# A change to a kernel

A Trainium2 kernel in raw Bass. Each change is traced through the code before it is run; then its result is given, and at the end why.

## The inputs

From the reference program:

~~~python
kernel_name = 'mk_recurrent_d2_jaxref_r4_be57a7'
~~~

The reference program's inputs, by name, type and shape:

~~~text
L0_attn_x: float32 [2, 2048, 256]
L0_attn_Wq: float32 [256, 256]
L0_attn_Wk: float32 [256, 256]
L0_attn_Wv: float32 [256, 256]
L0_attn_Wo: float32 [256, 256]
L0_ffn_router_w: float32 [256, 8]
L0_ffn_w1: float32 [8, 256, 1024]
L0_ffn_w2: float32 [8, 1024, 256]
L1_attn_W_qkv: float32 [256, 3072]
L1_attn_W_out: float32 [1024, 256]
L1_ffn_Wr: float32 [8, 256]
L1_ffn_We: float32 [8, 256, 256]
~~~

## The kernel

This version passes the check below. Parts that the changes do not touch are left out, as marked.

~~~python
from contextlib import ExitStack
import concourse.bass as bass
from concourse import mybir
F32 = mybir.dt.float32
BF16 = mybir.dt.bfloat16
F32R = mybir.dt.float32r
U32 = mybir.dt.uint32
I32 = mybir.dt.int32
ALU = mybir.AluOpType
ACT = mybir.ActivationFunctionType
X = mybir.AxisListType.X
P = 128
B, S, D = 2, 2048, 256
T = B * S
NT = T // P
CH = 512
TC = CH // P
NC = T // CH
KD = D // P
E = 8
H = 16
EPS = 1e-5
NEG = -1e30
FAR = 1e30
HIGHEST = 3.0e38
HD = D // H
# ... lines 27 to 30 left out
GH = 4
# ... lines 32 to 36 left out
PARTS = ((0, 0), (0, 1), (1, 0))
DH = 64
J = H * DH
# ... lines 40 to 50 left out
class Chain:
    def __init__(self, eng, sem):
        self.eng, self.sem, self.base, self.k = eng, sem, 0, 0
    def link(self, ins):
        self.k += 1
        ins.then_inc(self.sem, 1)
        self.eng.wait_ge(self.sem, self.base + self.k)
# ... lines 58 to 60 left out
    def sb(self, name, shape, dt=F32):
        return self.ctx.enter_context(self.nc.sbuf_tensor(self.prefix + name, shape, dt))
# ... lines 63 to 66 left out
def build_constants(nc, keep):
    with ExitStack() as ctx:
        st = Stage(nc, ctx, "c_")
# ... lines 70 to 72 left out
        def _(pool):
            ch = Chain(pool, pool_step)
            ch.link(pool.memset(keep["identity"][:, :], 0.0))
            ch.link(pool.affine_select(out=keep["identity"][:, :], in_=keep["identity"][:, :], compare_op=ALU.not_equal,
                                       fill=1.0, base=0, pattern=[[-1, P]], channel_multiplier=1))
            ch.link(pool.tensor_copy(keep["identity16"][:, :], keep["identity"][:, :]))
            ch.link(pool.memset(keep["ones16"][:, :], 1.0))
            ch.link(pool.affine_select(out=keep["before16"][:, :], in_=keep["ones16"][:, :], compare_op=ALU.is_gt,
                                       fill=0.0, base=0, pattern=[[1, P]], channel_multiplier=-1))
            ch.link(pool.memset(keep["zero16"][:, :], 0.0))
            ch.link(pool.affine_select(out=keep["mask_qk"][:, :], in_=keep["zero16"][:, :], compare_op=ALU.is_ge,
                                       fill=NEG, base=0, pattern=[[-1, P]], channel_multiplier=1))
            ch.link(pool.iota(keep["expert"][:, :, :], pattern=[[1, E], [0, NT]], base=0, channel_multiplier=0,
                              allow_small_or_imprecise_dtypes=True))
            ch.link(pool.iota(keep["expert8"][:, :, :], pattern=[[1, E], [0, NT]], base=E, channel_multiplier=0,
                              allow_small_or_imprecise_dtypes=True))
            for name, span in (("running0", NT), ("running1", NT // B)):
# ... lines 90 to 92 left out
def first_max(vec, ch, keep, logits, out_max, equal, first, onehot):
    ch.link(vec.tensor_reduce(out_max, logits.rearrange("p e t -> p t e"), X, ALU.max))
    ch.link(vec.tensor_tensor(equal, logits, out_max.unsqueeze(1).to_broadcast([P, E, NT]), ALU.is_equal))
    ch.link(vec.scalar_tensor_tensor(out=equal, in0=equal, scalar=-float(E), in1=keep["expert8"][:, :, :],
                                     op0=ALU.mult, op1=ALU.add))
    ch.link(vec.tensor_reduce(first, equal.rearrange("p e t -> p t e"), X, ALU.min))
    ch.link(vec.tensor_tensor(onehot, keep["expert"][:, :, :], first.unsqueeze(1).to_broadcast([P, E, NT]), ALU.is_equal))
def places(vec, ch, keep, running, tile_before, tile_total, total, scanned, place):
# ... lines 101 to 104 left out
    ch.link(vec.tensor_tensor(scanned, scanned, total, ALU.subtract))
# ... lines 106 to 119 left out
def low_part(eng, low, src, high):
    return eng.tensor_tensor(low, src, high.bitcast(F32), ALU.subtract)
# ... lines 122 to 125 left out
    for _ in range(3):
        ch.link(vec.scalar_tensor_tensor(out=half, in0=out, scalar=-0.5, in1=out, op0=ALU.mult, op1=ALU.mult))
        ch.link(vec.tensor_tensor(half, half, value, ALU.mult))
        ch.link(vec.scalar_tensor_tensor(out=out, in0=half, scalar=1.5, in1=out, op0=ALU.add, op1=ALU.mult))
ROOT_STEPS = 12
NORM_STEPS = ROOT_STEPS + 3
def layer_norm(vec, ch, src, dst, stats, mv, var, half, rstd, spare, before_write):
    for t in range(TC):
        ins = vec.bn_stats(stats[:, t, :], src[:, t, :])
# ... lines 135 to 137 left out
        ins = vec.bn_aggr(mv[:, t, :], stats[:, t, :])
# ... lines 139 to 142 left out
    for t in range(TC):
        ins = vec.tensor_scalar(dst[:, t, :], src[:, t, :], mv[:, t, 0:1], rstd[:, t:t + 1], ALU.subtract, ALU.mult)
    return ins
def stage_project(nc, io, keep, dram, early):
    with ExitStack() as ctx:
        st = Stage(nc, ctx, "p_")
# ... lines 149 to 165 left out
        pst = [st.ps(f"pst{k}", [P, CH]) for k in range(KD)]
# ... lines 167 to 192 left out
        def _(sp):
# ... lines 194 to 198 left out
            for n, name in enumerate(("wq", "wk")):
# ... lines 200 to 221 left out
            for c in range(NC - 4, NC):
# ... lines 223 to 225 left out
                if c == NC // B + 1:
                    for u in range(2):
                        for m in range(4):
                            sp.wait_ge(parts_stored[u][m], 16 * NC // B // 2)
                        sp.wait_ge(v_stored[u], 16 * NC // B // 2)
# ... lines 231 to 236 left out
        def _(vec):
            vec.memset(keep["zero"][:, :], 0.0)
            ch = Chain(vec, dve_step)
            def split_weights():
                vec.wait_ge(weights_landed, 64)
                for n, (hi, lo, src) in enumerate(((wqk_r[0][:, :, :, :], wqk_r[1][:, :, :, :], wqk[:, :, :, :]),
# ... lines 243 to 246 left out
            def normalise(c, n, u):
# ... lines 248 to 251 left out
                ch.base, ch.k = NORM_STEPS * c, 0
                layer_norm(vec, ch, xin[:, u, :, :], xn[:, u, :, :], stats[:, u, :, :], mv[:, u, :, :], var[:, u, :],
                           half[:, u, :], rstd[:, u, :], spare[:, :], before_write).then_inc(xn_ready, 1)
            def front(c, n, u):
                vec.wait_ge(high_ready, c + 1)
                wait(vec, v_ready, TC * ago(c))
                for k in range(KD):
                    ins = vec.tensor_tensor(xnt[u][1][:, k, :], pst[k][:, :], xnt[u][0][:, k, :].bitcast(F32), ALU.subtract)
# ... lines 260 to 262 left out
            def back(c, n, u):
                def rest_of(m):
                    wait(vec, parts_ready, 4 * (c - 1) + m + 1)
                    vec.wait_ge(first_part, 4 * c + m + 1)
                    vec.scalar_tensor_tensor(out=rest[:, m, :], in0=psq[m][:, :], scalar=HD ** -0.5 if m < 2 else 1.0,
                                             in1=parts[:, u, m, 0, :], op0=ALU.mult, op1=ALU.subtract).then_inc(rest_ready, 1)
                def third(m):
                    vec.wait_ge(second_part, 4 * c + m + 1)
                    vec.tensor_tensor(parts[:, u, m, 2, :], rest[:, m, :], parts[:, u, m, 1, :], ALU.subtract
# ... lines 272 to 280 left out
        def _(act):
            def front(c, n, u):
                act.wait_ge(turned, c + 1)
                wait(act, v_ready, TC * ago(c))
                act.copy(xnt[u][0][:, 0, :], pst[0][:, :])
                act.copy(xnt[u][0][:, 1, :], pst[1][:, :]).then_inc(high_ready, 1)
            def back(c, n, u):
                def first(m):
# ... lines 289 to 292 left out
                def second(m):
                    act.wait_ge(rest_ready, 4 * c + m + 1)
                    act.copy(parts[:, u, m, 1, :], rest[:, m, :]).then_inc(second_part, 1)
                def take_v(t):
# ... lines 297 to 299 left out
                    act.copy(vout[:, u, t, :], psv[t % 2][:, 0:D])
                    act.copy(logits[:, :, bass.ds(c * TC + t, 1)].rearrange("p e t -> p (e t)"),
                             psv[t % 2][:, D:D + E]).then_inc(v_copied, 1)
                for m in range(4):
                    first(m)
# ... lines 305 to 310 left out
        def _(pe):
            def product(bank, stationary, moving):
                pairs = [(k, a, b) for k in range(KD) for a, b in ((0, 0), (1, 0), (0, 1))]
                for n, (k, a, b) in enumerate(pairs):
                    ins = pe.matmul(bank, stationary(a, k), moving(b, k), start=(n == 0), stop=(n == len(pairs) - 1))
                return ins
            def front(c, n, u):
                pe.wait_ge(xn_ready, c + 1)
                wait(pe, xnt_ready, c)
                for t in range(TC):
                    for k in range(KD):
                        ins = pe.transpose(pst[k][:, t * P:(t + 1) * P], xn[:, u, t, k * P:(k + 1) * P],
# ... lines 323 to 343 left out
def attention_plan():
# ... lines 345 to 359 left out
    for g in range(GROUPS):
        for n, u in enumerate(maxima):
# ... lines 362 to 368 left out
        at = done / total
# ... lines 370 to 387 left out
    for n, (g, c, j) in enumerate(pairs):
# ... lines 389 to 409 left out
RING = 3
def load_group(eng, dram, qa, kb, rows, g, qk_signal, v_signal):
    first, u = (g // 2) * GH * HD, g % 2
    for r, part in enumerate(PARTS_K):
        eng.dma_start(kb[u][r * HD:(r + 1) * HD, :, :],
                      dram["qk_parts"][1, part, first:first + GH * HD, u * S:(u + 1) * S]
                      .rearrange("(h d) n -> d h n", d=HD)).then_inc(qk_signal, 16)
    for r, part in enumerate(PARTS_Q):
        for h in range(GH):
            eng.dma_start(qa[u][r * HD:(r + 1) * HD, :, h, :],
                          dram["qk_parts"][0, part, first + h * HD:first + (h + 1) * HD, u * S:(u + 1) * S]
                          .rearrange("d (c n) -> d c n", n=CH)).then_inc(qk_signal, 16)
    eng.dma_start(rows[u][:, :, :], dram["v"][u * S:(u + 1) * S, first:first + GH * HD].rearrange("(j p) d -> p j d", p=P)
                  ).then_inc(v_signal, 16)
PARTS_Q, PARTS_K = (0, 0, 1, 1, 0, 2), (0, 1, 0, 1, 2, 0)
class EarlyGroup:
    def __init__(self, nc, ctx):
        st = Stage(nc, ctx, "g_")
# ... lines 428 to 431 left out
        self.logits = st.sb("logits", [P, E, NT])
        self.qk_landed, self.v_landed = st.sem("qk_landed"), st.sem("v_landed")
        self.set_up = st.sem("set_up")
def stage_attention(nc, io, keep, dram, early):
# ... lines 436 to 442 left out
    with ExitStack() as ctx:
        st = Stage(nc, ctx, "a_")
# ... lines 445 to 448 left out
        probs = st.sb("probs", [P, 4, 2, CH])
# ... lines 450 to 454 left out
        sums = st.sb("sums", [P, CH])
# ... lines 456 to 458 left out
        top = st.sb("top", [P, NT])
        first = st.sb("first", [P, NT])
        big = {n: st.sb("r_" + n, [P, E, NT]) for n in ("equal", "onehot", "shifted", "expd", "scanned", "place")}
        onehot16 = st.sb("onehot16", [P, E, NT], BF16)
        counts = st.sb("counts", [P, 2, E, NT])
        small = st.sb("small", [P, 5, NT])
        ring = [st.ps(f"ring{k}", [P, CH]) for k in range(RING)]
        pss = [st.ps(f"pss{k}", [P, 2, CH]) for k in range(2)]
# ... lines 467 to 482 left out
        def _(pool):
# ... lines 484 to 495 left out
            for k in range(n):
                pool.dma_start(table[:, k * CH:(k + 1) * CH], keep["zero"][:, :]).then_inc(cleared, 16)
            idx = 0
            for s, r in plan:
                if s[0] == "S" and s[2:] == (QC - 1, 0, 0):
# ... lines 501 to 503 left out
                    if g in SCATTER_AT:
                        pool.wait_ge(cleared, 16 * n)
                        pool.wait_ge(slots_ready, 1)
                        for t in range(SCATTER_AT.index(g), NT, len(SCATTER_AT)):
# ... lines 508 to 511 left out
                if s[0] == "S" and s[4] % 2 == 1:
                    _, g, c, j, h = s
                    if j >= TC * c:
                        lo = (j - TC * c) * P
                        seen = probs[:, idx % 4, :, lo:lo + P]
                        pool.wait_ge(exp_done, idx + 1)
                        pool.affine_select(out=seen, in_=seen, compare_op=ALU.is_ge, fill=0.0, base=0,
                                           pattern=[[0, 2], [1, P]], channel_multiplier=-1).then_inc(future_cleared, 1)
                    idx += 1
            pool.wait_ge(scattered, 16 * NT)
# ... lines 522 to 544 left out
        def _(pe):
            def a_step(s, r):
                _, g, h, i, k = s
                keys = min(CH, (i + 1) * P - k * CH)
                diagonal = k == i // TC
                u, bank = g % 2, ring[r % RING]
                wait(pe, ring_taken, r + 1 - RING)
                ins = pe.matmul(bank[:, 0:keys], qa[u][0:QR, i // TC, h, (i % TC) * P:(i % TC + 1) * P],
                                kb[u][0:QR, h, k * CH:k * CH + keys], start=True, stop=not diagonal)
                if diagonal:
                    ins = pe.matmul(bank[:, keys - P:keys], keep["identity16"][:, :], keep["mask_qk"][:, :],
# ... lines 556 to 560 left out
            for s, r in plan:
# ... lines 562 to 573 left out
                elif s == ("RT", ROUTE_COUNT):
# ... lines 575 to 577 left out
                    pe.matmul(ring[r % RING][:, 0:E * NT], keep["before16"][:, :], oh, start=True, stop=True)
                    pe.matmul(ring[r % RING][:, E * NT:2 * E * NT], keep["ones16"][:, :], oh, start=True, stop=True
                              ).then_inc(ring_full, 1)
                elif s[0] == "S":
# ... lines 582 to 594 left out
                    ins = pe.matmul(pss[idx % 2][:, e, lo:CH], kb[u][0:MR, h, j * P:(j + 1) * P],
# ... lines 596 to 599 left out
                elif s[0] == "PV":
# ... lines 601 to 611 left out
                    for h in range(GH):
                        ins = pe.matmul(acc[32 * h:32 * h + 32, lo:CH], vg[u][:, j, h, :],
                                        probs[:, 2 * (pv % 2) + h // 2, h % 2, lo:CH],
# ... lines 615 to 627 left out
        def _(act):
# ... lines 629 to 636 left out
            for s, r in plan:
# ... lines 638 to 642 left out
                elif s[0] == "S" and s[4] % 2 == 1:
# ... lines 644 to 647 left out
                    act.activation(probs[:, idx % 4, :, lo:CH], pss[idx % 2][:, :, lo:CH], ACT.Exp).then_inc(exp_done, 1)
# ... lines 649 to 651 left out
                elif s[0] == "COPY":
# ... lines 653 to 655 left out
                    act.copy(sums[:, :], acc[:, :]).then_inc(sums_copied, 1)
# ... lines 657 to 661 left out
        def _(vec):
# ... lines 663 to 665 left out
            den, kept, chosen, clipped, slot = (small[:, k, :] for k in range(5))
            by_tile, flat = "p e t -> p t e", "p e t -> p (e t)"
            def spread(ap):
                return ap.unsqueeze(1).to_broadcast([P, E, NT])
            def route(n, r):
# ... lines 671 to 677 left out
                elif n == 3:
                    ch.link(vec.tensor_reduce(first[:, :], equal.rearrange(by_tile), X, ALU.min))
                elif n == 4:
                    ch.link(vec.tensor_tensor(onehot, keep["expert"][:, :, :], spread(first[:, :]), ALU.is_equal))
                elif n == 5:
                    vec.tensor_copy(onehot16[:, :, :], onehot).then_inc(onehot_ready, 1)
                    vec.tensor_tensor(shifted, L, spread(top[:, :]), ALU.subtract).then_inc(shifted_ready, 1)
# ... lines 685 to 692 left out
                elif n == 8:
                    ch.link(vec.tensor_tensor(scanned, scanned, total, ALU.subtract))
# ... lines 695 to 711 left out
                elif n == 17:
                    ch.link(vec.scalar_tensor_tensor(out=slot, in0=first[:, :], scalar=float(CAP0), in1=clipped,
                                                     op0=ALU.mult, op1=ALU.add))
                elif n == 18:
                    ch.link(vec.tensor_copy(keep["slot_get"][:, :], slot))
                elif n == 19:
                    ch.link(vec.scalar_tensor_tensor(out=clipped, in0=kept, scalar=-SKIP, in1=slot,
# ... lines 719 to 723 left out
            for s, r in plan:
                bank = ring[r % RING]
                if s[0] == "A":
                    _, g, h, i, k = s
                    keys = min(CH, (i + 1) * P - k * CH)
                    vec.wait_ge(ring_full, r + 1)
                    vec.tensor_reduce(best[:, i // TC, h * TC + i % TC, k:k + 1], bank[:, 0:keys], X, ALU.max
                                      ).then_inc(ring_taken, 1)
                elif s[0] == "M":
# ... lines 733 to 736 left out
                    ch.link(vec.tensor_tensor(neg_rest[:, :], neg[:, :], neg_parts[:, 0, :], ALU.subtract))
                    ch.link(vec.tensor_copy(neg_parts[:, 1, :], neg_rest[:, :]))
                    vec.tensor_tensor(neg_parts[:, 2, :], neg_rest[:, :], neg_parts[:, 1, :], ALU.subtract
                                      ).then_inc(m_split, 1)
                elif s[0] == "MT":
# ... lines 742 to 744 left out
                    vec.tensor_copy(neg_rows[:, c % 2, :], bank[0:3 * GH * TC, 0:P // 2].bitcast(BF16)).then_inc(ring_taken, 1)
                elif s[0] == "RT":
                    route(s[1], r)
                elif s[0] == "O":
                    _, g, c = s
                    vec.wait_ge(ring_full, r + 1)
                    t4 = bank[:, :].rearrange("p (t h x) -> p t h x", t=TC, h=GH)
# ... lines 752 to 756 left out
def stage_experts(nc, io, keep, dram):
    ST = CAP0 // P
    PIECES = 2 * KD
    with ExitStack() as ctx:
        st = Stage(nc, ctx, "e_")
# ... lines 762 to 770 left out
        pst = [st.ps(f"pst{k}", [P, CAP0]) for k in range(KD)]
# ... lines 772 to 788 left out
        def weight_piece(u, m):
            if m < KD:
                return w1[u][:, m, :], w1_r[u][0][:, m, :], w1_r[u][1][:, m, :]
            some = slice((m - KD) * FT // KD, (m - KD + 1) * FT // KD)
            return w2[u][:, some, :], w2_r[u][0][:, some, :], w2_r[u][1][:, some, :]
        def low_piece(eng, e, u, m, ready):
            src, high, low = weight_piece(u, m)
            eng.wait_ge(w_high, PIECES * e + m + 1)
            eng.tensor_tensor(low, src, high.bitcast(F32), ALU.subtract).then_inc(ready, 1)
# ... lines 798 to 821 left out
        def _(pe):
            def turn(e, u, landed_count):
                pe.wait_ge(landed[u], landed_count)
                wait(pe, rows_ready, e)
                for t in range(ST):
                    for k in range(KD):
                        ins = pe.transpose(pst[k][:, t * P:(t + 1) * P], rows[:, u, t, k * P:(k + 1) * P],
# ... lines 829 to 831 left out
            for e, u, i, last in experts(pe):
# ... lines 833 to 837 left out
                for f in range(FT):
                    wait(pe, gelu_ready, FT * e + f - 3)
                    pairs = [(k, a, b) for k in range(KD) for a, b in PARTS]
                    for n, (k, a, b) in enumerate(pairs):
# ... lines 842 to 846 left out
                for t in range(ST):
                    wait(pe, y_taken, ST * e + t - 1)
                    for f in range(FT):
                        if t == 0:
                            pe.wait_ge(hidden_ready, FT * e + f + 1)
                        for a, b in PARTS:
                            ins = pe.matmul(psy[t % 2][:, :], hidden[u][a][:, f, t * P:(t + 1) * P], w2_r[u][b][:, f, :],
                                            start=(f == 0 and (a, b) == PARTS[0]),
                                            stop=(f == FT - 1 and (a, b) == PARTS[-1]))
                    ins.then_inc(y_ready, 1)
        @block.scalar
        def _(act):
            def high_piece(u, m):
                src, high, _ = weight_piece(u, m)
                act.copy(high, src).then_inc(w_high, 1)
            def high_rows(e, u):
                act.wait_ge(turned, e + 1)
                wait(act, h_ready, FT * (e - 1))
                act.copy(rows_r[u][0][:, 0, :], pst[0][:, :])
                act.copy(rows_r[u][0][:, 1, :], pst[1][:, :]).then_inc(turn_high, 1)
# ... lines 867 to 869 left out
            for e, u, i, last in experts(act):
                for f in range(FT):
# ... lines 872 to 877 left out
                    act.copy(hidden[u][0][:, f, :], gelu[:, f % 4, :]).then_inc(h_high, 1)
# ... lines 879 to 888 left out
        def _(vec):
            def low_rows(e, u):
                vec.wait_ge(turn_high, e + 1)
                for k in range(KD):
                    ins = vec.tensor_tensor(rows_r[u][1][:, k, :], pst[k][:, :], rows_r[u][0][:, k, :].bitcast(F32),
                                            ALU.subtract)
# ... lines 895 to 898 left out
            for e, u, i, last in experts(vec):
                for f in range(FT):
                    vec.wait_ge(h_high, FT * e + f + 1)
                    vec.tensor_tensor(hidden[u][1][:, f, :], gelu[:, f % 4, :], hidden[u][0][:, f, :].bitcast(F32),
                                      ALU.subtract).then_inc(hidden_ready, 1)
# ... lines 904 to 910 left out
def stage_join(nc, io, keep, dram):
    with ExitStack() as ctx:
        st = Stage(nc, ctx, "j_")
# ... lines 914 to 929 left out
        logits = st.sb("logits", [P, E, NT])
        names3 = ("equal", "onehot0", "onehot1", "both", "masked", "total", "scanned", "place", "fits")
        big = {n: st.sb("r_" + n, [P, E, NT]) for n in names3}
        both16 = st.sb("both16", [P, E, NT], BF16)
        small = {n: st.sb("s_" + n, [P, NT]) for n in ("top0", "top1", "first0", "first1", "gap", "ratio", "den", "w0", "w1")}
        pst = [st.ps(f"pst{k}", [P, CH]) for k in range(KD)]
        psx = [st.ps(f"psx{k}", [P, CH]) for k in range(KD)]
        pss = [st.ps(f"pss{k}", [P, 2, D]) for k in range(2)]
        psl = st.ps("psl", [P, TC, E])
        psc = st.ps("psc", [P, 2, E * NT])
        EARLY = 6
        piece = st.sb("piece", [P, EARLY, J])
        pieces = []
        for k in range(KD):
            for n in range(3):
                at = slice(n * J, (n + 1) * J)
                pieces.append((io["w_qkv"][k * P:(k + 1) * P, at], *(keep["wqkv"][r][:, k, at] for r in range(2))))
            for n in range(E * D // J):
                es = slice(n * J // D, (n + 1) * J // D)
# ... lines 949 to 972 left out
        def _(sp):
# ... lines 974 to 983 left out
            def load_piece(m):
                into = piece[:, m % EARLY, :]
                if len(pieces[m][0].shape) == 3:
                    into = into.rearrange("p (e d) -> p e d", d=D)
                if m >= EARLY:
                    sp.wait_ge(piece_ready, m - EARLY + 1)
                sp.dma_start(into, pieces[m][0]).then_inc(piece_landed[m % EARLY], 16)
# ... lines 991 to 1025 left out
        def _(pe):
# ... lines 1027 to 1035 left out
            def front(c, n, u):
                pe.wait_ge(in_landed[u], 32 * (n + 1))
                wait(pe, ot_ready, c)
                for t in range(TC):
                    for k in range(KD):
                        ins = pe.transpose(pst[k][:, t * P:(t + 1) * P], oin[:, u, t, k * P:(k + 1) * P],
# ... lines 1042 to 1047 left out
                for t in range(TC):
                    for k in range(KD):
                        ins = pe.matmul(pss[t // 2][:, t % 2, :], ot[:, u, k, t * P:(t + 1) * P], wo[:, k, :],
# ... lines 1051 to 1068 left out
        def _(act):
            def high_piece(m):
                act.wait_ge(piece_landed[m % EARLY], 16 * (m // EARLY + 1))
                act.copy(pieces[m][1], piece[:, m % EARLY, :]).then_inc(piece_high, 1)
            def take_logits(c):
                act.wait_ge(l_ready, c + 1)
                act.copy(logits[:, :, bass.ds(c * TC, TC)].rearrange("p e t -> p t e"), psl[:, :, :]).then_inc(l_taken, 1)
            def front(c, n, u):
                act.wait_ge(o_turned, c + 1)
                wait(act, s_ready, ago(c))
                act.copy(ot[:, u, 0, :], pst[0][:, :])
                act.copy(ot[:, u, 1, :], pst[1][:, :]).then_inc(ot_ready, 1)
# ... lines 1081 to 1088 left out
            def back(c, n, u):
                act.wait_ge(x_turned, c + 1)
                wait(act, xnt_stored[u], 16 * n)
                act.copy(xnt[:, u, 0, :], psx[0][:, :])
                act.copy(xnt[:, u, 1, :], psx[1][:, :]).then_inc(xnt_ready, 1)
# ... lines 1094 to 1105 left out
        def _(vec):
            ch = Chain(vec, dve_step)
            def front(c, n, u):
                ch.base, ch.k = NORM_STEPS * c, 0
# ... lines 1110 to 1112 left out
                for k in range(2):
                    ins = vec.tensor_tensor(silu[:, u, 2 * k:2 * k + 2, :], pss[k][:, :, :], silu[:, u, 2 * k:2 * k + 2, :],
# ... lines 1115 to 1124 left out
            ch.base, ch.k = NORM_STEPS * NC, 0
# ... lines 1126 to 1131 left out
            ch.link(vec.tensor_tensor(b["both"], b["onehot0"], b["onehot1"], ALU.add))
            vec.tensor_copy(both16[:, :, :], b["both"]).then_inc(onehot_ready, 1)
            vec.tensor_tensor(s["gap"], s["top1"], s["top0"], ALU.subtract).then_inc(gap_ready, 1)
# ... lines 1135 to 1141 left out
            for w, oh in (("w0", "onehot0"), ("w1", "onehot1")):
                ch.link(vec.tensor_tensor(b[oh], b[oh], s[w].unsqueeze(1).to_broadcast([P, E, NT]), ALU.mult))
            ch.link(vec.tensor_tensor(b["both"], b["onehot0"], b["onehot1"], ALU.add))
            ch.link(vec.tensor_tensor(keep["coef"][:, :, :].rearrange("p t e -> p e t"), b["both"], b["fits"], ALU.mult))
PAIRS = H // 2
def window_steps():
# ... lines 1148 to 1151 left out
    for p in range(PAIRS):
# ... lines 1153 to 1164 left out
    if s[0] == "W":
        return "act"
    if s[0] == "E":
        return "dve"
    if s[0] == "T":
        return "act"
    return "dve"
class Uses:
    def __init__(self, kinds, ahead, steps):
        self.kinds = kinds
        self.ahead = ahead
        self.every = [s for s in steps if s[0] in kinds]
        assert len(ahead) % 2 == 0 and len(self.every) % 2 == 0
    def emptied(self, who, t):
        return sum(emptier(s) == who for s in self.ahead) + t * sum(emptier(s) == who for s in self.every)
    def filled(self, t):
        return len(self.ahead) + t * len(self.every)
    def within(self, order, n, who=None):
        mine = [s for s in order if s[0] in self.kinds][:n]
        return len([s for s in mine if who is None or emptier(s) == who])
    def index(self, order, step):
        return [s for s in order if s[0] in self.kinds].index(step)
def stage_windows(nc, io, keep, dram, out):
    steps = window_steps()
    ending_steps = [s for s in steps if s[0] != "X"]
    last_steps = [s for s in ending_steps if s[0] not in ("W", "QR", "KR", "R")]
    work = Uses(("W", "E"), [("W", n) for n in range(6)], steps)
    turns = Uses(("T", "R"), [("R", n) for n in range(4)], steps)
    with ExitStack() as ctx:
# ... lines 1194 to 1200 stand in the diff
        raw = st.sb("raw", [P, 2, J])
# ... lines 1202 to 1209 stand in the diff
        probs = st.sb("probs", [P, 4, 2, 2 * P])
        pt = st.sb("pt", [P, 2, 4, P])
        ot = st.sb("ot", [P, PAIRS, P])
        y = st.sb("y", [P, D])
        sig = st.sb("sig", [P, D])
        res = st.sb("res", [P, 2, D])
        psw = [st.ps(f"psw{k}", [P, CH]) for k in range(2)]
        pss = [st.ps(f"pss{k}", [P, 2, 2 * P]) for k in range(2)]
        pst = [st.ps(f"pst{k}", [P, 4, P]) for k in range(2)]
        pso = st.ps("pso", [P, 4, P])
        psy = st.ps("psy", [P, D])
        pool_set = st.sem("pool_set")
        x_high, x_ready, turn_high = st.sem("x_high"), st.sem("x_ready"), st.sem("turn_high")
        rope_landed = [st.sem(f"rope_landed{u}") for u in range(2)]
        xt_landed = [st.sem(f"xt_landed{u}") for u in range(2)]
        x1_landed = [st.sem(f"x1_landed{u}") for u in range(2)]
        work_ready, s_ready, t_ready = st.sem("work_ready"), st.sem("s_ready"), st.sem("t_ready")
        work_taken = {w: st.sem("work_taken_" + w) for w in ("act", "dve")}
        turn_taken = {w: st.sem("turn_taken_" + w) for w in ("act", "dve")}
        top_ready, exp_ready, inv_ready, p_ready = (st.sem("top_ready"), st.sem("exp_ready"), st.sem("inv_ready"),
                                                    st.sem("p_ready"))
        pv_done, ot_ready, y_ready, out_ready = st.sem("pv_done"), st.sem("ot_ready"), st.sem("y_ready"), st.sem("out_ready")
        q_rotated, k_rotated = st.sem("q_rotated"), st.sem("k_rotated")
        sig_ready, res_step = st.sem("sig_ready"), st.sem("res_step")
        stored = [st.sem(f"stored{u}") for u in range(2)]
        dve_step, pool_step = st.sem("dve_step"), st.sem("pool_step")
        keys_cleared = st.sem("keys_cleared")
        block = ctx.enter_context(nc.Block())
        out_rows = out.rearrange("b s d -> (b s) d")
        def tiles(eng):
# ... lines 1240 to 1247 stand in the diff
        def rotary(eng, r, n, table):
            src = raw[:, r, :]
            cos, sin, minus_sin = (rope[:, table, k, :] for k in range(3))
            if n < 2:
                return eng.tensor_tensor(heads(crossed[:, r, :])[:, :, n, :], heads(src)[:, :, 1 - n, :],
                                         (minus_sin, sin)[n].unsqueeze(1).to_broadcast(wide), ALU.mult)
            half = slice((n % 2) * J // 2, (n % 2 + 1) * J // 2)
            if n < 4:
                return eng.tensor_tensor(rot[:, r, half].rearrange("p (h x) -> p h x", x=DH // 2),
                                         src[:, half].rearrange("p (h x) -> p h x", x=DH // 2),
                                         cos.unsqueeze(1).to_broadcast([P, H, DH // 2]), ALU.mult)
            return eng.tensor_tensor(rot[:, r, half], rot[:, r, half], crossed[:, r, half], ALU.add)
        @block.sync
        def _(sp):
            def load_x(at, u):
                sp.dma_start(xnt[:, u, :, :], dram["xnt1"][:, :, bass.ds(at, P)].rearrange("k p n -> p k n")
                             ).then_inc(xt_landed[u], 16)
            def load_rope(at, u):
                sp.dma_start(rope[:, u, :, :], io["rope"][bass.ds(at, P), :, :]).then_inc(rope_landed[u], 16)
            for u in range(2):
                load_x(u * P, u)
                load_rope(u * P, u)
            for t, u, i, order in tiles(sp):
                at = snap(sp, t * P)
                if not (isinstance(t, int) and t >= NT - 2):
                    ahead = snap(sp, (t + 2) * P)
                    sp.wait_ge(x_ready, t + 1)
                    load_x(ahead, u)
                    sp.wait_ge(q_rotated, t + 1)
                    sp.wait_ge(k_rotated, t + 1)
                    load_rope(ahead, u)
                sp.wait_ge(out_ready, t + 1)
                sp.dma_start(out_rows[bass.ds(at, P), :], res[:, u, :]).then_inc(stored[u], 16)
            for u in range(2):
                sp.wait_ge(stored[u], 16 * (NT // 2))
        @block.gpsimd
        def _(pool):
            ch = Chain(pool, pool_step)
            def low_rows(tile, u):
                pool.wait_ge(x_high, tile + 1)
                pool.tensor_tensor(xr[1][:, u, :, :], xnt[:, u, :, :], xr[0][:, u, :, :].bitcast(F32), ALU.subtract
                                   ).then_inc(x_ready, 1)
            def rotate(n, t, taken, table, landed):
                if n == 0:
                    pool.wait_ge(rope_landed[table], landed)
                    wait(pool, work_taken["act"], taken)
                    wait(pool, t_ready, turns.filled(t))
                    wait(pool, k_rotated, t + 1)
                ins = rotary(pool, 1, n, table)
                if n < 5:
                    ch.link(ins)
# ... lines 1299 to 1310 stand in the diff
            for n in range(6):
                rotate(n, -1, 4, 0, 16)
            start = ch.k
            for t, u, i, order in tiles(pool):
                ch.base, ch.k = start + t * 5, 0
                for s in order:
                    if s[0] == "N":
                        p = s[1]
                        wait(pool, inv_ready, PAIRS * t + p + 1)
                        pool.tensor_tensor(probs[:, p % 4, :, :], probs[:, p % 4, :, :],
                                           inv[:, :, p:p + 1].to_broadcast([P, 2, 2 * P]), ALU.mult).then_inc(p_ready, 1)
                    elif s[0] == "KR":
                        rotate(s[1], t, work.emptied("act", t) + 4, 1 - u, 16 * (i + 1 + u))
                    elif s[0] == "X":
                        low_rows(t + 2, u)
        @block.tensor
        def _(pe):
            def bank_free(use, taken, order, t, n):
                if n < 2:
                    for who in ("act", "dve"):
                        wait(pe, taken[who], use.emptied(who, t))
                else:
                    before = [s for s in order if s[0] in use.kinds][n - 2]
                    who = emptier(before)
                    wait(pe, taken[who], use.emptied(who, t) + use.within(order, n - 1, who))
            def widths(bank, src, moving):
                pairs = [(k, a, b) for k in range(KD) for a, b in PARTS]
                for m, (k, a, b) in enumerate(pairs):
                    ins = pe.matmul(psw[bank][:, :], xr[a][:, src, k, :], moving(b, k),
                                    start=(m == 0), stop=(m == len(pairs) - 1))
                return ins
            def project(n, bank, src):
                widths(bank, src, lambda r, k: wqkv[r][:, k, n * CH:(n + 1) * CH]).then_inc(work_ready, 1)
            def turn(n, bank, tile):
                pe.wait_ge(q_rotated if n < 2 else k_rotated, tile + 1)
                for j in range(4):
                    pair = 4 * (n % 2) + j
                    ins = pe.transpose(pst[bank][:, j, :], rot[:, n // 2, pair * P:(pair + 1) * P], keep["identity"][:, :])
                ins.then_inc(t_ready, 1)
            pe.wait_ge(x_ready, 1)
            for n in range(6):
                wait(pe, work_taken["act"], n - 1)
                project(n, n % 2, 0)
            for n in range(4):
                if n >= 2:
                    pe.wait_ge(turn_taken["dve"], n - 1)
                turn(n, n % 2, 0)
            pe.wait_ge(pool_set, 1)
            for t, u, i, order in tiles(pe):
                w = r = 0
                for s in order:
                    if s[0] == "S":
                        p = s[1]
                        if p == 0:
# ... lines 1365 to 1375 stand in the diff
                        if s[1] == 0:
                            pe.wait_ge(x_ready, t + 2)
                        project(s[1], w % 2, 1 - u)
                        w += 1
                    elif s[0] == "E":
                        bank_free(work, work_taken, order, t, w)
                        widths(w % 2, u, lambda r, k: we[r][:, k, 2 * s[1]:2 * s[1] + 2, :]).then_inc(work_ready, 1)
                        w += 1
                    elif s[0] == "T":
                        p = s[1]
# ... lines 1386 to 1393 stand in the diff
                    elif s[0] == "R":
                        bank_free(turns, turn_taken, order, t, r)
                        turn(s[1], r % 2, t + 1)
                        r += 1
                    elif s[0] == "PV":
                        p = s[1]
                        n = turns.index(order, ("T", p))
                        who = emptier(("T", p))
                        wait(pe, turn_taken[who], turns.emptied(who, t) + turns.within(order, n + 1, who))
                        if p == 0:
                            pe.wait_ge(work_taken["act"], work.emptied("act", t))
# ... lines 1405 to 1415 stand in the diff
                        for p in range(PAIRS):
                            if p % 4 == 0:
                                wait(pe, ot_ready, 2 * t + p // 4 + 1)
                            ins = pe.matmul(psy[:, :], ot[:, p, :], wout[:, p, :], start=(p == 0), stop=(p == PAIRS - 1))
                        ins.then_inc(y_ready, 1)
        @block.scalar
        def _(act):
            def take_work(n, t, filled, bank):
                act.wait_ge(work_ready, filled)
                half = slice((n % 2) * CH, (n % 2 + 1) * CH)
                if n < 4:
                    wait(act, (q_rotated, k_rotated)[n // 2], t + 1)
                    into = raw[:, n // 2, half]
                else:
                    wait(act, pv_done, PAIRS * t)
                    into = v[(t + 1) % 3][:, half]
                act.activation(into, psw[bank][:, :], ACT.Copy, scale=-DH ** -0.5 if n < 2 else 1.0
                               ).then_inc(work_taken["act"], 1)
            def high_turned(n, t, filled, bank, into):
# ... lines 1435 to 1446 stand in the diff
                act.copy(xr[0][:, u, :, :], xnt[:, u, :, :]).then_inc(x_high, 1)
            for u in range(2):
                high_rows(u, u, 16)
            for n in range(6):
                take_work(n, -1, n + 1, n % 2)
            act.wait_ge(keys_cleared, 1)
            for n in range(4):
                high_turned(n, -1, n + 1, n % 2, 0)
            act.wait_ge(pool_set, 1)
            for t, u, i, order in tiles(act):
                wait(act, out_ready, t - 1)
                act.dma_start(x1[:, u, :], dram["x1"][bass.ds(t * P, P), :]).then_inc(x1_landed[u], 16)
                w = r = 0
                for s in order:
                    if s[0] == "S":
                        p = s[1]
                        if p == 0:
                            wait(act, inv_ready, PAIRS * t)
                        act.wait_ge(top_ready, PAIRS * t + p + 1)
                        wait(act, t_ready, turns.filled(t) + (turns.index(order, ("T", p - 4)) + 1 if p >= 4 else 0))
                        for e in range(2):
                            ins = act.activation(probs[:, p % 4, e, :], pss[p % 2][:, e, :], ACT.Exp, bias=top[:, e, p:p + 1],
                                                 scale=-1.0, accum_out=rows[:, e, p:p + 1])
                        ins.then_inc(exp_ready, 1)
                    elif s[0] == "W":
                        take_work(s[1], t, work.filled(t) + w + 1, w % 2)
                        w += 1
                    elif s[0] == "E":
                        w += 1
                    elif s[0] in ("T", "R"):
                        if s[0] == "T":
                            wait(act, t_ready, turns.filled(t) + r + 1)
                            wait(act, pv_done, PAIRS * t + max(s[1] - 1, 0))
                            act.copy(pt[:, s[1] % 2, :, :], pst[r % 2][:, :, :]).then_inc(turn_taken["act"], 1)
                        elif s[0] == "R":
                            high_turned(s[1], t, turns.filled(t) + r + 1, r % 2, 1 - u)
                        r += 1
                    elif s[0] == "X":
                        act.wait_ge(work_ready, work.filled(t + 1))
                        high_rows(t + 2, u, 16 * (i + 2))
                    elif s[0] == "PV" and s[1] % 4 == 3:
                        half = s[1] // 4
                        wait(act, pv_done, PAIRS * t + s[1] + 1)
                        if half == 0:
                            wait(act, y_ready, t)
                        act.copy(ot[:, 4 * half:4 * half + 4, :], pso[:, :, :]).then_inc(ot_ready, 1)
                    elif s[0] == "G":
                        act.wait_ge(work_taken["dve"], work.emptied("dve", t + 1))
                        wait(act, out_ready, t)
                        act.activation(sig[:, :], y[:, :], ACT.Exp, scale=-1.0).then_inc(sig_ready, 1)
# ... lines 1497 to 1506 stand in the diff
            def rotate(n, t, taken, table, landed):
                if n == 0:
                    vec.wait_ge(rope_landed[table], landed)
                    wait(vec, work_taken["act"], taken)
                    wait(vec, t_ready, turns.filled(t))
                    wait(vec, q_rotated, t + 1)
                ins = rotary(vec, 0, n, table)
                if n < 5:
                    ch.link(ins)
                else:
                    ins.then_inc(q_rotated, 1)
# ... lines 1518 to 1530 stand in the diff
            for n in range(4):
                low_turned(n, -1, n + 1, n % 2, 0)
            start = ch.k
            per_tile = 5 + 4 + 3
            for t, u, i, order in tiles(vec):
                ch.base, ch.k = start + t * per_tile, 0
                w = r = 0
                for s in order:
                    if s[0] == "S":
                        p = s[1]
                        vec.wait_ge(s_ready, PAIRS * t + p + 1)
                        for e in range(2):
                            scores = pss[p % 2][:, e, :]
                            ins = vec.tensor_tensor_reduce(out=scores, in0=scores, in1=mask_of(t), scale=1.0, scalar=HIGHEST,
                                                           op0=ALU.add, op1=ALU.min, accum_out=top[:, e, p:p + 1])
                        ins.then_inc(top_ready, 1)
                    elif s[0] == "N":
                        p = s[1]
                        if p == 0:
                            wait(vec, p_ready, PAIRS * t)
                        wait(vec, exp_ready, PAIRS * t + p + 1)
                        vec.reciprocal(inv[:, :, p], rows[:, :, p]).then_inc(inv_ready, 1)
                    elif s[0] == "QR":
                        rotate(s[1], t, work.emptied("act", t) + 2, 1 - u, 16 * (i + 1 + u))
                    elif s[0] == "W":
                        w += 1
                    elif s[0] == "E":
                        n = s[1]
# ... lines 1559 to 1591 left out
def make_program(nc, io, out, upto=7):
# ... lines 1593 to 1601 left out
    with ExitStack() as ctx:
        st = Stage(nc, ctx)
        keep = {
# ... lines 1605 to 1610 left out
            "expert": st.sb("expert", [P, E, NT]),
            "expert8": st.sb("expert8", [P, E, NT]),
            "running0": st.sb("running0", [P, E, NT]),
            "running1": st.sb("running1", [P, E, NT]),
            "gate": st.sb("gate", [P, NT]),
            "slot_get": st.sb("slot_get", [P, NT], U32),
            "slot_put": st.sb("slot_put", [P, NT], U32),
            "zero": st.sb("zero", [P, CH]),
            "coef": st.sb("coef", [P, NT, E]),
        }
        build_constants(nc, keep)
        with ExitStack() as front:
            keep["xn_all"] = Stage(nc, front).sb("xn_all", [P, NT, D])
# ... lines 1624 to 1631 left out
        keep["wout"] = st.sb("wout", [P, PAIRS, D])
# ... lines 1633 to 1637 left out
def declare(nc, inputs):
# ... lines 1639 to 1653 left out
    out = nc.dram_tensor("out_0", [B, S, D], F32, kind="ExternalOutput").ap()
    return named, io, out
def tables():
    import numpy as np
    inv_freq = (1.0 / np.power(np.float32(10000.0), np.arange(0, DH, 2, dtype=np.float32) / np.float32(DH))).astype(np.float32)
# ... lines 1659 to 1669 left out
~~~

## The check

Each version is built for the chip and then run in the instruction-level simulator with its race detector on. The run must end, and the outputs must be finite and agree with the reference within bounds. A version can fail by a data race, a semaphore race, a deadlock, NaN or inf, wrong values, a read of memory that it has not written, or a refusal by the build. The simulator fills memory that was never written with NaN and refuses most reads of bytes that still belong to an earlier tile.

## Change 1, to the kernel above

~~~diff
--- before.py
+++ after.py
@@ -1194,7 +1194,7 @@
         st = Stage(nc, ctx, "w_")
         wqkv, we, wout = keep["wqkv"], keep["we"], keep["wout"]
         rope = st.sb("rope", [P, 2, 3, DH // 2])
-        masks = st.sb("masks", [P, 2, 2, P])
+        masks = st.sb("masks", [P, 4, P])
         xnt = st.sb("xnt", [P, 2, KD, P])
         xr = [st.sb(f"xr{r}", [P, 2, KD, P], F32R) for r in range(2)]
         x1 = st.sb("x1", [P, 2, D])
@@ -1202,8 +1202,9 @@
         rot = st.sb("rot", [P, 2, J])
         crossed = st.sb("crossed", [P, 2, J])
         v = [st.sb(f"v{k}", [P, J]) for k in range(3)]
-        kd = [[st.sb(f"kd{u}_{r}", [P, PAIRS, 2, P], F32R) for r in range(2)] for u in range(2)]
-        qt = [st.sb(f"qt{r}", [P, PAIRS, P], F32R) for r in range(2)]
+        qs = st.sb("qs", [P, PAIRS, 2, P], F32R)
+        ks = st.sb("ks", [P, PAIRS, 2, 2, P], F32R)
+        kl = st.sb("kl", [P, PAIRS, 2, P], F32R)
         top = st.sb("top", [P, 2, PAIRS])
         rows = st.sb("rows", [P, 2, PAIRS])
         inv = st.sb("inv", [P, 2, PAIRS])
@@ -1240,8 +1241,8 @@
             for t in range(NT):
                 yield t, t % 2, t // 2, steps if t < NT - 2 else (ending_steps, last_steps)[t % 2]
         def mask_of(t):
-            first = t % (NT // B) == 0
-            return masks[:, 0 if first else 1, :, :].rearrange("p r k -> p (r k)")
+            first = 2 if t % (NT // B) == 0 else t % 2
+            return masks[:, first:first + 2, :].rearrange("p r k -> p (r k)")
         def heads(ap):
             return ap.rearrange("p (h s x) -> p h s x", s=2, x=DH // 2)
         wide = [P, H, DH // 2]
@@ -1299,12 +1300,13 @@
                 else:
                     ins.then_inc(k_rotated, 1)
             low_rows(0, 0)
-            ch.link(pool.memset(masks[:, :, :, :], 0.0))
-            ch.link(pool.affine_select(out=masks[:, :, 1, :], in_=masks[:, :, 1, :], compare_op=ALU.is_ge, fill=FAR, base=0,
-                                       pattern=[[0, 2], [-1, P]], channel_multiplier=1))
-            ch.link(pool.affine_select(out=masks[:, 1, 0, :], in_=masks[:, 1, 0, :], compare_op=ALU.is_ge, fill=FAR, base=0,
+            ch.link(pool.memset(masks[:, 0:3, :], 0.0))
+            for own in (0, 2):
+                ch.link(pool.affine_select(out=masks[:, own, :], in_=masks[:, own, :], compare_op=ALU.is_ge, fill=FAR, base=0,
+                                           pattern=[[-1, P]], channel_multiplier=1))
+            ch.link(pool.affine_select(out=masks[:, 1, :], in_=masks[:, 1, :], compare_op=ALU.is_ge, fill=FAR, base=0,
                                        pattern=[[1, P]], channel_multiplier=-1))
-            ch.link(pool.memset(masks[:, 0, 0, :], FAR))
+            ch.link(pool.memset(masks[:, 3, :], FAR))
             pool.memset(v[2][:, :], 0.0).then_inc(pool_set, 1)
             low_rows(1, 1)
             pool.wait_ge(pool_set, 1)
@@ -1365,11 +1367,10 @@
                             for who in ("act", "dve"):
                                 wait(pe, turn_taken[who], turns.emptied(who, t))
                         wait(pe, exp_ready, PAIRS * t + max(p - 1, 0))
-                        for role, keys in enumerate((kd[1 - u], kd[u])):
-                            scores = pss[p % 2][:, :, role * P:(role + 1) * P]
-                            for a, b in PARTS:
-                                ins = pe.matmul(scores, qt[a][:, p, :], keys[b][:, p, :, :], start=(a, b) == PARTS[0],
-                                                stop=(a, b) == PARTS[-1])
+                        for e in range(2):
+                            head = slice(e * DH, (e + 1) * DH)
+                            pe.matmul(pss[p % 2][:, e, :], qs[:, p, e, :], ks[:, p, e, :, :], start=True, stop=False)
+                            ins = pe.matmul(pss[p % 2][:, e, :], qs[head, p, e, :], kl[head, p, :, :], start=False, stop=True)
                         ins.then_inc(s_ready, 1)
                     elif s[0] == "W":
                         bank_free(work, work_taken, order, t, w)
@@ -1386,8 +1387,8 @@
                         wait(pe, p_ready, PAIRS * t + p + 1)
                         bank_free(turns, turn_taken, order, t, r)
                         for e in range(2):
-                            for role in range(2):
-                                ins = pe.transpose(pst[r % 2][:, 2 * e + role, :], probs[:, p % 4, e, role * P:(role + 1) * P],
+                            for slot in range(2):
+                                ins = pe.transpose(pst[r % 2][:, 2 * e + slot, :], probs[:, p % 4, e, slot * P:(slot + 1) * P],
                                                    keep["identity"][:, :])
                         ins.then_inc(t_ready, 1)
                         r += 1
@@ -1405,11 +1406,12 @@
                             wait(pe, ot_ready, 2 * t)
                         if p == 4:
                             wait(pe, ot_ready, 2 * t + 1)
-                        for role in range(2):
+                        for slot in range(2):
+                            values = v[(t if slot == u else t - 1) % 3]
                             for e in range(2):
                                 h = 2 * p + e
-                                ins = pe.matmul(pso[e * DH:(e + 1) * DH, p % 4, :], v[(t + 2 + role) % 3][:, h * DH:(h + 1) * DH],
-                                                pt[:, p % 2, 2 * e + role, :], start=(role == 0), stop=(role == 1))
+                                ins = pe.matmul(pso[e * DH:(e + 1) * DH, p % 4, :], values[:, h * DH:(h + 1) * DH],
+                                                pt[:, p % 2, 2 * e + slot, :], start=(slot == 0), stop=(slot == 1))
                         ins.then_inc(pv_done, 1)
                     elif s[0] == "OUT":
                         wait(pe, out_ready, t)
@@ -1435,12 +1437,13 @@
                 wait(act, t_ready, filled)
                 wait(act, s_ready, PAIRS * (t + 1))
                 four = slice(4 * (n % 2), 4 * (n % 2) + 4)
-                if n < 2:
-                    ins = act.copy(qt[0][:, four, :], pst[bank][:, :, :])
-                else:
-                    for e in range(2):
-                        head = slice(e * DH, (e + 1) * DH)
-                        ins = act.copy(kd[into][0][head, four, e, :], pst[bank][head, :, :])
+                heads2 = [slice(e * DH, (e + 1) * DH) for e in range(2)]
+                for e in range(2):
+                    if n < 2:
+                        ins = act.copy(qs[heads2[e], four, e, :], pst[bank][heads2[e], :, :])
+                    else:
+                        act.copy(ks[heads2[1 - e], four, e, into, :], pst[bank][heads2[e], :, :])
+                        ins = act.copy(ks[heads2[e], four, e, into, :], pst[bank][heads2[e], :, :])
                 ins.then_inc(turn_high, 1)
             def high_rows(tile, u, landed):
                 act.wait_ge(xt_landed[u], landed)
@@ -1497,10 +1500,10 @@
         @block.vector
         def _(vec):
             ch = Chain(vec, dve_step)
-            for u in range(2):
-                for r in range(2):
-                    for two in range(0, PAIRS, 2):
-                        ins = vec.tensor_copy(kd[u][r][:, two:two + 2, :, :], keep["zero"][:, :])
+            for two in range(0, PAIRS, 2):
+                vec.tensor_copy(ks[:, two:two + 2, :, 1, :], keep["zero"][:, :])
+            for four in range(0, PAIRS, 4):
+                ins = vec.tensor_copy(kl[:, four:four + 4, 1, :], keep["zero"][:, :])
             ins.then_inc(keys_cleared, 1)
             vec.wait_ge(keys_cleared, 1)
             vec.wait_ge(pool_set, 1)
@@ -1518,13 +1521,14 @@
             def low_turned(n, t, count, bank, into):
                 wait(vec, turn_high, count)
                 four = slice(4 * (n % 2), 4 * (n % 2) + 4)
-                if n < 2:
-                    ins = vec.tensor_tensor(qt[1][:, four, :], pst[bank][:, :, :], qt[0][:, four, :].bitcast(F32), ALU.subtract)
-                else:
-                    for e in range(2):
-                        head = slice(e * DH, (e + 1) * DH)
-                        ins = vec.tensor_tensor(kd[into][1][head, four, e, :], pst[bank][head, :, :],
-                                                kd[into][0][head, four, e, :].bitcast(F32), ALU.subtract)
+                for e in range(2):
+                    head, other = slice(e * DH, (e + 1) * DH), slice((1 - e) * DH, (2 - e) * DH)
+                    if n < 2:
+                        ins = vec.tensor_tensor(qs[other, four, e, :], pst[bank][head, :, :],
+                                                qs[head, four, e, :].bitcast(F32), ALU.subtract)
+                    else:
+                        ins = vec.tensor_tensor(kl[head, four, into, :], pst[bank][head, :, :],
+                                                ks[head, four, e, into, :].bitcast(F32), ALU.subtract)
                 ins.then_inc(turn_taken["dve"], 1)
             for n in range(6):
                 rotate(n, -1, 2, 0, 16)
~~~

### Trace

1. The hunks, in diff order.
   - `masks` goes from `[P,2,2,P]` to `[P,4,P]`.
   - `kd`/`qt` become `qs [P,8,2,128]`, `ks [P,8,2,2,128]` and `kl [P,8,2,128]`, all F32R.
   - `mask_of` picks two adjacent masks.
   - Pool builds four masks with five links, where it had four.
   - The S step writes `pss[p % 2][:, e, :]` with a 128-row and a 64-row matmul per head.
   - T transposes are renamed to `slot`, and PV picks `v` by slot.
   - `high_turned` copies into `qs`/`ks`.
   - The Vector prologue zeroes slot 1 of `ks` and `kl`.
   - `low_turned` writes `qs` and `kl`.

2. Space and declarations. Masks stay at 2048 bytes per partition. The old keys and queries took 4*8192 + 2*4096 = 40960. The new ones take 8192 + 16384 + 8192 = 32768. The stage shrinks.

3. Masks. The memset zeroes 0, 1 and 2. Masks 0 and 2 keep zero where `channel - k >= 0`, else FAR (own tile, causal). Mask 1 keeps zero where `k - channel >= 0` (previous tile). Mask 3 is all FAR. NT = 32, so first tiles are t = 0 and t = 16, both with u = 0.
   - t=0 takes 2:4, own in slot 0 and FAR in slot 1.
   - t=1 takes 1:3, previous in slot 0 and own in slot 1.
   - t=2 takes 0:2, own in slot 0 and previous in slot 1.
   - t=31 takes 1:3.
   
   Every slice stays within four. Whether these match the key slots is tested in step 6.

4. Does the fifth pool link upset a count? `start = ch.k` is taken after the prologue, so it moves by one with the links, and `ch.base = start + t * 5` follows five linked rotary steps per tile. Each `link` waits for its own total. The last mask write is linked before the `v[2]` memset raises `pool_set`, and Vector waits `vec.wait_ge(pool_set, 1)` before any score. The count is closed by `start = ch.k`.

5. Algebra of the scores. `pst[bank]` holds head 2p on partitions 0-63 and head 2p+1 on 64-127. For e=0, ACT writes the high query to `qs[0:64, four, 0]` and Vector writes the low query to `qs[64:128, four, 0]`. For e=1 the high part is on 64:128 and the low part on 0:64. `ks[.., e, slot]` has head e's high key on both halves, written by the two copies `heads2[1 - e]` and `heads2[e]`. The 128-row product gives qh*kh + ql*kh. The 64-row product over `head` gives qh*kl, because `kl[head]` is head e's low key. These are exactly the three terms of `PARTS` ((0,0),(0,1),(1,0)). The old zero padding between the heads is no longer needed, since each head has its own stationary.

6. Slots by tile. The prologue has `into = 0`, so tile 0 lands in slot 0. At tile t, R passes `1 - u` for tile t+1. Tile 1 is in slot 1, tile 2 in slot 0, and so on: the current tile is always in slot u. This agrees with the masks of step 3.
   PV takes `v[t % 3]` when slot == u, else `v[(t-1) % 3]`. At t=0, slot 1 is `v[2]`, zeroed by Pool. At t=1, slot 0 is `v[0]` and slot 1 `v[1]`. At t=16, slot 1 is `v[0]`, old but finite, with probability zero by FAR. At t=31, slot 1 is `v[1]` and slot 0 `v[0]`. The writer fills `v[(t + 1) % 3]`, distinct from both, after `pv_done` reaches 8t.

7. Is anything read unwritten? Tile 0 reads both slots of `ks` and `kl`. Slot 1 of `ks` is zeroed by four copies of [P,2,2,128] = 512 elements, and slot 1 of `kl` by two copies of [P,4,128] = 512, each matching `zero` with 512. Slot 0 is covered by n=2 and n=3 for pairs 0-3 and 4-7, both heads and both halves. `qs` is covered by n=0 and n=1: high on the head half, low on the other. All bytes have writers before S at tile 0, which waits `turn_taken["dve"]`. The clear's increment rides on the last Vector copy of the in-order queue, and ACT waits `keys_cleared` before writing.

8. Can a new key or query overwrite one still read? ACT waits `s_ready` for `PAIRS * (t + 1)` before any turned copy of tile t. That is the last S of tile t, incremented on its final matmul, and the Trainium skill's TensorE page states that matmuls start and complete in program order. Vector writes only after `turn_high` reaches the count, so its `qs[other]` and `kl` writes are also behind that wait. While Vector runs e=0 it reads `qs[0:64,..,0]` and writes `qs[64:128,..,0]`; the e=1 instruction uses the other e index. No overlap occurs between the two. ACT's increment is on its last copy, and its queue is strict FIFO, so the earlier copies are covered.

9. PSUM accumulation. `pss` has 2*256*4 = 2048 bytes, one bank. The order is e=0 start, e=0 add, e=1 start, e=1 add. Does the second start damage head 0? The Trainium skill's PSUM page says `first_mm` clears bits and not data over the whole bank. Head 0's group has already ended, so its columns 0-255 stay. The e=1 add finds its own bits set. Bank reuse still waits `exp_ready` at 8t + max(p-1, 0), so for p=2 it is one past p=0's exp. The PV groups still start at slot 0 and stop at slot 1, as separate partition halves.

10. Row tiles: could the 64-row matmuls collide in one bank? The e=0 one uses rows 0-63, the e=1 one rows 64-127, and between them stands the e=1 matmul on all 128 rows, which shares rows with both. After the e=1 one, the next S uses the other bank. No two disjoint row tiles are adjacent on one bank. In program order the full matmul separates them.

11. Operand legality. Stationary [64,128] and moving [64,2,128] both start at partition 0 or 64, matching row groups; the output of 256 columns fits one bank. The flattened output against a 3-D moving operand has the same 256 elements, the form `widths` also issues with `psw` and `we`. ACT and Vector write to the opposite half from their inputs, at starts 0 and 64. In `low_turned` one input is PSUM and one SBUF, both at the same start, so neither the two-PSUM rule nor the two-SBUF quadrant hazard applies. The Trainium skill treats an output start quadrant separately from the inputs' and does not forbid a difference.

12. Weighing. No fault was found. The riskiest new access is the Vector write of `qs[other, four, e, :]` across halves while PE reads the full `qs[:, p, e, :]`. It is closed by `wait(act, s_ready, PAIRS * (t + 1))` behind `turn_high` on one side and PE's `turn_taken` waits on the other. The residual doubt is the builder's treatment of 64-row F32R matmuls at partition 64. The forecast is a pass.

Verdict before the run: it passes the check (chance of passing: 88 in 100).

### Result

The version failed with a data race.

~~~text
PsumBankConflict: PSUM bank conflict (core 0): PE WRITE(w_pss0) and the earlier PE WRITE(w_pss0) both use PSUM bank 2, partitions 0-31, and nothing orders them: the earlier instruction is PE instruction #6490 and engine PE is only synchronized with PE instructions through #6488. PSUM collision: two Tensor Engine matmuls from different row tiles (stationary operands at SBUF partitions 0 and 64, tiling mode 64x128) write the same PSUM bank quadrant (partitions 0-127 and 0-127) without ordering. The PE array runs different row tiles of one tiling mode concurrently; on trn2 this is NRT error 1004 (PSUM_COLLISION) at 4 or more fp32 columns per matmul and silently wrong sums at 1-2 columns.
Prior Instruction I-19268 :  PE Matmult out=[dt.float32@w_pss0_set:[[512, 128], [1, 256]]] in=[dt.float32r@w_kl_set:[[2048, 64], [1, 256]], dt.float32r@w_qs_set:[[2048, 64], [1, 128]]] start_tensor_calc=False stop_tensor_calc=True tile_size=(64, 128) tile_position=(0, 0) 
Current Instruction I-19270 :  PE Matmult out=[dt.float32@w_pss0_set+256:[[512, 128], [1, 256]]] in=[dt.float32r@w_kl_set+131072:[[2048, 64], [1, 256]], dt.float32r@w_qs_set+131200:[[2048, 64], [1, 128]]] start_tensor_calc=False stop_tensor_calc=True tile_size=(64, 128) tile_position=(64, 0)  update:S[w_s_ready]++1
~~~

## Trying a fix

Both PE writes go to bank 2 of `pss0`. The prior one is e=0's `qs[head, p, e, :]`, `kl[head, p, :, :]` product, stationary at partition 0; the current one, at `w_pss0_set+256`, is e=1's, stationary at partition 64. Both use mode 64x128. Step 10 relied on the full matmul between them, #6491 by position, but queue order does not order row tiles: PE is synchronized only through #6488, before #6490. The 64-row slice in the S step set this off. A repair can be a wait or an explicit drain between the tiles, or no row tiles at all. Separate banks are not free: the stage's tiles fill all eight. A full-height `kl` per head, zero in the other head's half, removes both row tiles, keeps four matmuls and adds no PE wait. No other printed matmul of this stage slices its contraction rows.

~~~diff
--- before.py
+++ after.py
@@ -1205,5 +1205,5 @@
         qs = st.sb("qs", [P, PAIRS, 2, P], F32R)
         ks = st.sb("ks", [P, PAIRS, 2, 2, P], F32R)
-        kl = st.sb("kl", [P, PAIRS, 2, P], F32R)
+        kl = st.sb("kl", [P, PAIRS, 2, 2, P], F32R)
         top = st.sb("top", [P, 2, PAIRS])
         rows = st.sb("rows", [P, 2, PAIRS])
@@ -1369,7 +1369,6 @@
                         wait(pe, exp_ready, PAIRS * t + max(p - 1, 0))
                         for e in range(2):
-                            head = slice(e * DH, (e + 1) * DH)
                             pe.matmul(pss[p % 2][:, e, :], qs[:, p, e, :], ks[:, p, e, :, :], start=True, stop=False)
-                            ins = pe.matmul(pss[p % 2][:, e, :], qs[head, p, e, :], kl[head, p, :, :], start=False, stop=True)
+                            ins = pe.matmul(pss[p % 2][:, e, :], qs[:, p, e, :], kl[:, p, e, :, :], start=False, stop=True)
                         ins.then_inc(s_ready, 1)
                     elif s[0] == "W":
@@ -1503,6 +1502,6 @@
             for two in range(0, PAIRS, 2):
                 vec.tensor_copy(ks[:, two:two + 2, :, 1, :], keep["zero"][:, :])
-            for four in range(0, PAIRS, 4):
-                ins = vec.tensor_copy(kl[:, four:four + 4, 1, :], keep["zero"][:, :])
+            for pair in range(PAIRS):
+                ins = vec.tensor_copy(kl[:, pair, :, :, :], keep["zero"][:, :])
             ins.then_inc(keys_cleared, 1)
             vec.wait_ge(keys_cleared, 1)
@@ -1528,5 +1527,5 @@
                                                 qs[head, four, e, :].bitcast(F32), ALU.subtract)
                     else:
-                        ins = vec.tensor_tensor(kl[head, four, into, :], pst[bank][head, :, :],
+                        ins = vec.tensor_tensor(kl[head, four, e, into, :], pst[bank][head, :, :],
                                                 ks[head, four, e, into, :].bitcast(F32), ALU.subtract)
                 ins.then_inc(turn_taken["dve"], 1)
~~~

All four score matmuls now contract 128 rows, so no row tiles meet in `pss`. The low product gives qh*kl plus ql times zero; the eight clears of 512 elements cover `kl`, and `low_turned` never writes the padded halves. Keys and queries return to 40960 bytes per partition, as before the change. Semaphore counts stay. The remaining risk is a second fault in the slots or masks that this early stop hid; their recount holds, so a pass is likely. Chance of passing: 90 in 100.

The patched version passed the check.

The run confirms that the pair in the S step was the only fault the check reported, though the patched version was not run on a chip. The patch cures it without an added wait. It gives up the 64-row low product and the saved 8192 bytes per partition. `psy` is `[P, D]`, half a bank of data, and still no whole bank is free.

## Why change 1 failed

The deciding rule comes from the Trainium skill's PSUM page and from the checker: software has to order writes of different row tiles of one tiling mode into one bank and quadrant, and separate columns do not help. A 128-row matmul between them, with no semaphore wait, does not count as ordering. Before the change every score matmul contracted all 128 rows, over the zero padding of `kd`, so no row tile existed.

Whether a chip is harmed is unclear. The page's measurement is of collisions between row tiles of one tiling mode; this version, with a full-array matmul between them, was run only in the simulator.

The trace in hindsight. Step 10 found the exact pair and then closed it wrongly: "No two disjoint row tiles are adjacent on one bank. In program order the full matmul separates them." It assumed that a matmul sharing rows with both counts as ordering. The printed S step showed `head` at 0 and 64, one bank `pss[p % 2]` and no wait inside `for e in range(2)`.

Step 8's use of program order for the last matmul's increment is sound, but that order does not rule out concurrent writes by row tiles. Step 12 placed its doubt on 64-row operands at partition 64 and ranked a `qs` overwrite as riskiest, so it passed over the PSUM pair. The space, mask, slot and link counts of steps 2 to 7 hold, and the patched version rests on the same masks, slots and link counts.

Step 9 is off in one phrase: for p=2 the wait is for 8t + 1, which is exactly the count that p=0's exp brings and not one past it; the bank reuse is still guarded.

To carry over. When a change contracts over fewer than 128 rows, list each matmul's row tile and PSUM bank. Two different row tiles of one tiling mode into one bank and quadrant need a wait or an explicit drain between them, and neither separate columns nor a full-array matmul between them satisfies this checker.
